# A change to a kernel

A Trainium2 kernel in Tile. Each change is traced through the code before it is run; then its result is given, and at the end why.

## The inputs

From the reference program:

~~~python
kernel_name = 'mk_conv_attn_hybrid_d4_conv_nhwc128_369ff0'
~~~

The reference program's inputs, by name, type and shape:

~~~text
x: float32 [4, 64, 64, 128]
L0_conv_w_in: float32 [128, 512]
L0_conv_conv_w: float32 [3, 3, 1, 256]
L0_conv_conv_b: float32 [256]
L0_conv_w_xproj: float32 [256, 40]
L0_conv_w_dt: float32 [8, 256]
L0_conv_b_dt: float32 [256]
L0_conv_A_log: float32 [256, 16]
L0_conv_D_param: float32 [256]
L0_conv_ln_w: float32 [256]
L0_conv_ln_b: float32 [256]
L0_conv_w_out: float32 [256, 128]
L1_conv_Wf: float32 [128, 128]
L1_conv_bf: float32 [128]
L1_conv_Wi: float32 [128, 128]
L1_conv_bi: float32 [128]
L1_conv_Wd: float32 [128, 128]
L1_conv_bd: float32 [128]
L1_conv_A_real: float32 [64, 7, 7]
L1_conv_A_imag: float32 [64, 7, 7]
L1_conv_B_real: float32 [64, 7, 7]
L1_conv_B_imag: float32 [64, 7, 7]
L2_attn_rotation_params: float32 [16384]
L2_attn_entangle_params: float32 [16384]
L2_attn_Wq: float32 [128, 128]
L2_attn_Wk: float32 [128, 128]
L2_attn_Wv: float32 [128, 128]
L2_ffn_gate_w: float32 [64, 128]
L2_ffn_gate_b: float32 [64]
L2_ffn_weight1: float32 [64, 129, 512]
L2_ffn_weight2: float32 [64, 513, 128]
L3_attn_w_down: float32 [16, 128]
L3_attn_b_down: float32 [16]
L3_attn_in_proj_w: float32 [48, 16]
L3_attn_in_proj_b: float32 [48]
L3_attn_out_proj_w: float32 [16, 16]
L3_attn_out_proj_b: float32 [16]
L3_attn_w_up: float32 [128, 16]
L3_attn_b_up: float32 [128]
L3_attn_gate: float32 [1]
L3_attn_ln_gamma: float32 [128]
L3_attn_ln_beta: float32 [128]
L3_ffn_router_w: float32 [128, 8]
L3_ffn_router_b: float32 [8]
L3_ffn_expert_w: float32 [8, 128, 128]
L3_ffn_expert_b: float32 [8, 128]
~~~

## The kernel

This version passes the check below. Parts that the changes do not touch are left out, as marked.

~~~python
from contextlib import ExitStack
import concourse.bass as bass
from concourse import mybir
from concourse.masks import make_identity
F32 = mybir.dt.float32
U32 = mybir.dt.uint32
AF = mybir.ActivationFunctionType
ALU = mybir.AluOpType
AX = mybir.AxisListType
PSUM = bass.MemoryType.PSUM
DRAM = bass.MemoryType.DRAM
P = 128
B = 4
HW = 64
S = HW * HW
NT = S // P
D = 128
BLK = 512
NBLK = S // BLK
DI = 256
NST = 16
RANK = 8
TC = 64
NCHUNK = S // TC
NH0 = NST // 2
QC = 4
CG = 32
PADW = HW + 2
C = 64
KS = 7
STEPS = 16
UT = 8
E2 = 64
H2 = 512
EG = 4
DK = 16
NH = 4
HD = 4
WIN = 144
STRIDE = 72
HALF = 72
NW = (S - WIN) // STRIDE + 1
COVER = (NW - 1) * STRIDE + WIN
GW = 3
E3 = 8
def tl(pool, shape, tag, dtype=F32, bufs=None):
    return pool.tile(shape, dtype, name=tag, tag=tag, bufs=bufs)
class Common:
    def __init__(self, ctx, tc, cst):
        self.tc, self.nc = tc, tc.nc
        nc = tc.nc
        pool = ctx.enter_context(tc.tile_pool(name="common", bufs=1))
        self.pool = pool
        self.ident = tl(pool, [P, P], "ident")
        make_identity(nc, self.ident)
        self.gmat = tl(pool, [P, P], "gmat")
        nc.sync.dma_start(self.gmat, cst["gmat"])
        self.ones = tl(pool, [P, P], "ones")
        nc.vector.memset(self.ones, 1.0)
        self.eps5 = tl(pool, [P, 1], "eps5")
        nc.vector.memset(self.eps5, 1e-5)
        self.tiny = tl(pool, [P, 1], "tiny")
        nc.vector.memset(self.tiny, 1e-8)
    def rsqrt(self, out, var, tmp):
        nc = self.nc
        nc.scalar.activation(tmp, var, AF.Sqrt, bias=self.eps5[:, 0:1])
        nc.vector.reciprocal(out, tmp)
    def load_transposed(self, dst, src, pool, pp, tag, cols=P):
        nc = self.nc
        rows = src.shape[0]
        w = tl(pool, [P, P], "lt_in")
        nc.sync.dma_start(w[0:rows, 0:cols], src)
        ps = tl(pp, [P, BLK], tag)
        nc.tensor.transpose(ps[0:cols, 0:rows], w[0:rows, 0:cols], self.ident[0:rows, 0:rows])
        nc.vector.tensor_copy(dst, ps[0:cols, 0:rows])
    def transpose4(self, dst, src, pp, tag, act):
        nc = self.nc
        ps = tl(pp, [P, BLK], tag)
        for i in range(4):
            nc.tensor.transpose(ps[:, i * P : (i + 1) * P], src[:, i, :], self.ident)
        if act:
            nc.scalar.copy(dst, ps)
        else:
            nc.vector.tensor_copy(dst, ps)
    def group_norm(self, xT, stats, pool, pp, tag):
# ... lines 86 to 117 left out
            )
def softplus(nc, out, x, u, w):
    nc.scalar.activation(u, u, AF.Exp, scale=-1.0)
    nc.vector.tensor_scalar(w, u, 1.0, None, ALU.add)
    nc.vector.scalar_tensor_tensor(u, w, 1.0, u, ALU.subtract, ALU.subtract)
    nc.scalar.activation(w, w, AF.Ln)
    nc.vector.scalar_tensor_tensor(out, x, 0.0, u, ALU.max, ALU.subtract)
    nc.vector.tensor_tensor(out, out, w, ALU.add)
def layer0(cm, x, W, x1, also, kept):
    tc, nc = cm.tc, cm.nc
    wl = kept.enter_context(tc.tile_pool(name="l0k", bufs=1))
    dr = kept.enter_context(tc.tile_pool(name="l0dram", bufs=2, space=DRAM))
    with ExitStack() as ctx:
        ctx.enter_context(nc.allow_non_contiguous_dma(reason="parameters laid over partitions"))
        wp = ctx.enter_context(tc.tile_pool(name="l0w", bufs=1))
        big = ctx.enter_context(tc.tile_pool(name="l0big", bufs=3))
        tmp = ctx.enter_context(tc.tile_pool(name="l0t", bufs=10))
        t4 = ctx.enter_context(tc.tile_pool(name="l0t4", bufs=4))
        yb = ctx.enter_context(tc.tile_pool(name="l0y", bufs=2))
        p2 = ctx.enter_context(tc.tile_pool(name="l0p2", bufs=2))
        db = ctx.enter_context(tc.tile_pool(name="l0db", bufs=3, space=PSUM))
        pp = ctx.enter_context(tc.tile_pool(name="l0pp", bufs=1, space=PSUM))
        w_in = tl(wp, [P, 4 * P], "w_in")
        nc.sync.dma_start(w_in, W["w_in"])
        w_xp = tl(wp, [P, 2, RANK + 2 * NST], "w_xp")
        nc.sync.dma_start(w_xp, W["w_xproj"].rearrange("(h p) o -> p h o", p=P))
        w_dt = tl(wp, [RANK, DI], "w_dt")
        nc.sync.dma_start(w_dt, W["w_dt"])
        w_out = tl(wl, [P, 2, D], "w_out")
        nc.sync.dma_start(w_out, W["w_out"].rearrange("(h p) o -> p h o", p=P))
        vec = tl(wl, [P, 5, 2], "vec")
        for i, name in enumerate(("conv_b", "b_dt", "D_param", "ln_w", "ln_b")):
            nc.sync.dma_start(vec[:, i, :], W[name].rearrange("(h p) -> p h", p=P))
        A = tl(wp, [P, 2, 2, NH0], "A")
        for p in range(2):
            nc.sync.dma_start(
                A[p * TC : (p + 1) * TC].rearrange("p h g n -> p (h g) n"),
                W["A_log"][:, p * NH0 : (p + 1) * NH0].rearrange("(g d) n -> d g n", d=TC),
            )
        nc.scalar.activation(A, A, AF.Exp)
        nc.vector.tensor_scalar(A, A, -1.0, None, ALU.mult)
        d4 = tl(wp, [P, 2], "d4")
        nc.vector.tensor_scalar(d4, vec[:, 2, :], 4.0, None, ALU.mult)
        avg = tl(wl, [P, P], "avg")
        nc.vector.memset(avg, 1.0 / DI)
        mask = tl(wp, [P, TC], "mask")
        nc.vector.tensor_copy(mask[0:TC, :], cm.ident[0:TC, 0:TC])
        nc.vector.tensor_copy(mask[TC:P, :], cm.ident[TC:P, TC:P][:, ::-1])
        flip = tl(wp, [P, P], "flip")
        nc.vector.memset(flip, 0.0)
        for p in range(2):
            half = slice(p * TC, (p + 1) * TC)
            nc.vector.tensor_copy(flip[half, half], cm.ident[half, half][:, ::-1])
        both = tl(wp, [P, TC], "both")
        nc.vector.tensor_copy(both[0:TC, :], cm.ident[0:TC, 0:TC])
        nc.vector.tensor_copy(both[TC:P, :], cm.ident[TC:P, TC:P])
        cdiag = tl(wp, [3 * CG, 8, 3, CG], "cdiag")
        three = tl(wp, [3 * CG, CG], "three")
        cw = tl(wp, [3 * CG, 3, 8], "cw")
        for dy in range(3):
            rows = slice(dy * CG, (dy + 1) * CG)
            nc.vector.tensor_copy(three[rows], cm.ident[rows, rows])
            for dx in range(3):
                nc.sync.dma_start(
                    cw[rows, dx, :], W["conv_w"][dy, dx, 0].rearrange("(g p) -> p g", p=CG)
                )
        for g in range(8):
            for dx in range(3):
                nc.scalar.activation(
                    cdiag[:, g, dx, :], three, AF.Copy, scale=cw[:, dx, g : g + 1]
                )
        dA = []
        for i in range(2):
            t = tl(wp, [P, QC, 2, NH0, TC], f"dA{i}")
            for c in range(QC):
                nc.vector.memset(t[:, c, :, :, 0:1], 0.0)
            dA.append(t)
        yp = tl(pp, [P, 2, 2, TC], "yp")
        BT = tl(wp, [P, NCHUNK, NST], "BT")
        xc_d = tl(dr, [8, CG, PADW * PADW + 2], "xc_d", bufs=1)
        padded = []
        for i in range(2):
            t = tl(wp, [P, 8, PADW], f"padded{i}")
            nc.vector.memset(t, 0.0)
            padded.append(t)
        for h in range(2):
            frame = xc_d[4 * h : 4 * h + 4].rearrange("g p s -> (g p) s")
            line = padded[h].rearrange("p r w -> p (r w)")
            nc.sync.dma_start(frame[:, 0:PADW], line[:, 0:PADW])
            nc.sync.dma_start(frame[:, (PADW - 1) * PADW :], line[:, 0 : PADW + 2])
        dg_d = tl(dr, [NCHUNK, P, NST * TC], "dg_d", bufs=1)
        img = {}
        def begin(b):
            img[b] = {
                "zs": tl(dr, [P, 2, S], "zs"),
                "dl": tl(dr, [2, P, S], "dl_d"),
                "ct": tl(dr, [NCHUNK, NST, TC], "ct_d"),
                "xT": tl(dr, [2, S, P], "xT_d"),
                "dT": tl(dr, [2, NCHUNK, 2, TC, P], "dT_d"),
                "y0": tl(dr, [P, 2, S], "y0_d"),
                "yr": tl(dr, [P, 2, S], "yr_d"),
            }
        def tokens(b, k, pool=tmp):
            xb = tl(pool, [P, 4, D], "t2k")
            nc.sync.dma_start(
                xb, x[b, k * BLK : (k + 1) * BLK, :].rearrange("(t p) c -> p t c", p=P)
            )
            return xb
        def turned(ps, src):
            for i in range(4):
                nc.tensor.transpose(ps[:, i * P : (i + 1) * P], src[:, i, :], cm.ident)
        def front(b, bank):
            begin(b)
            stats = tl(p2, [P, NBLK, 6], "gn_st", bufs=1)
            xb = tokens(b, 0)
            for k in range(NBLK):
                ps = bank()
                turned(ps, xb)
                nc.vector.bn_stats(stats[:, k, :], ps)
                xb = tokens(b, (k + 1) % NBLK)
                yield
            mv = tl(p2, [P, 2], "gn_mv", bufs=1)
            nc.vector.bn_aggr(mv, stats)
            yield
            pm = bank()
            nc.tensor.matmul(pm[:, 0:1], lhsT=cm.gmat, rhs=mv[:, 0:1], start=True, stop=True)
            gm = tl(p2, [P, 4], "gn_s", bufs=1)
            nc.vector.tensor_copy(gm[:, 0:1], pm[:, 0:1])
            dv = tl(p2, [P, 2], "gn_d", bufs=1)
            nc.vector.tensor_tensor(dv[:, 0:1], mv[:, 0:1], gm[:, 0:1], ALU.subtract)
            nc.vector.scalar_tensor_tensor(
                dv[:, 1:2], dv[:, 0:1], dv[:, 0:1], mv[:, 1:2], ALU.mult, ALU.add
            )
            yield
            pv = bank()
            nc.tensor.matmul(pv[:, 0:1], lhsT=cm.gmat, rhs=dv[:, 1:2], start=True, stop=True)
# ... lines 254 to 259 left out
            for k in range(NBLK):
                cols = slice(k * BLK, (k + 1) * BLK)
                ps = bank()
                turned(ps, xb)
# ... lines 264 to 270 left out
                for i in (2, 3, 0, 1):
# ... lines 272 to 275 left out
                    if i > 1:
                        t = tl(tmp, [P, BLK], "t2k")
                        nc.scalar.activation(t, ps, AF.Silu)
                        nc.sync.dma_start(img[b]["zs"][:, i - 2, cols], t)
                    else:
                        nc.scalar.copy(
                            padded[i][:, :, 1 : HW + 1], ps.rearrange("p (r w) -> p r w", w=HW)
# ... lines 283 to 289 left out
        def shifted(i, pool, tag):
            k, h = divmod(i, 2)
            x3 = [tl(pool, [3 * CG, 2, 8 * PADW], tag) for _ in range(2)]
            for dy in range(3):
                s0 = (8 * k + dy) * PADW
                for i in range(2):
                    nc.sync.dma_start(
                        x3[i][dy * CG : (dy + 1) * CG],
                        xc_d[4 * h + 2 * i : 4 * h + 2 * i + 2, :, s0 : s0 + 8 * PADW]
                        .rearrange("g p s -> p g s"),
                    )
            return x3
        def middle(b, bank, pool, tag, ahead):
            ready = [shifted(i, pool, tag) for i in range(ahead)]
            for k in range(NBLK):
                cols = slice(k * BLK, (k + 1) * BLK)
                xa = []
                for h in range(2):
# ... lines 308 to 328 left out
                    for i in range(4):
                        nc.tensor.transpose(
                            ps[:, i * P : (i + 1) * P], xa[h][:, i * P : (i + 1) * P], cm.ident
                        )
                    t = tl(tmp, [P, 4, P], "t2k")
# ... lines 334 to 338 left out
                ps = bank()
                n = RANK + 2 * NST
                for h in range(2):
                    nc.tensor.matmul(
# ... lines 343 to 350 left out
                nc.sync.dma_start(
                    img[b]["ct"][8 * k : 8 * k + 8].rearrange("c n t -> n c t"),
                    xd[RANK + NST : n, :].rearrange("n (c t) -> n c t", t=TC),
                )
                yield
                ps = bank()
                pb = ps[:, 0 : 8 * NST].rearrange("p (c n) -> p c n", n=NST)
                for c in range(8):
                    for j in range(2):
                        nc.tensor.matmul(
                            pb[j * TC : (j + 1) * TC, c, :],
                            lhsT=xr[0:n, c, :] if j else xd[0:n, c * TC : (c + 1) * TC],
                            rhs=cm.ident[0:n, RANK : RANK + NST], start=True, stop=True,
                        )
                nc.vector.tensor_copy(BT[:, 8 * k : 8 * k + 8, :], pb)
# ... lines 366 to 391 left out
                for h in range(2):
                    t = None
                    for j in range(2):
                        ps = bank()
                        if j == 0:
                            for i in range(4):
                                nc.tensor.transpose(
                                    ps[:, i * P : (i + 1) * P], rs[h][:, i * P : (i + 1) * P],
                                    cm.ident,
                                )
                        else:
                            nc.tensor.matmul(
                                ps, lhsT=flip, rhs=t.rearrange("p t c -> p (t c)"),
# ... lines 405 to 414 left out
        def back(b, bank, tmp=tmp, t4=t4):
            def fetched(k, *names):
                ts = [tl(t4, [P, 2, BLK], "t4k") for _ in names]
                for t, name in zip(ts, names):
                    nc.sync.dma_start(t, img[b][name][:, :, k * BLK : (k + 1) * BLK])
                return ts
            (y0,) = fetched(0, "y0")
            yield
            for k in range(NBLK):
                cols = slice(k * BLK, (k + 1) * BLK)
                xr = tokens(b, k, tmp)
                y, zl = fetched(k, "yr", "zs")
# ... lines 427 to 475 left out
        def place(I):
            u, c = divmod(I, NCHUNK)
            return divmod(u, 2) + (c,)
        def views(t, c):
            return (
                t[:, c * TC : (c + 1) * TC],
                t[:, c::TC],
                t[:, S - (c + 1) * TC : S - c * TC],
                t[:, TC - 1 - c :: TC],
            )
        def load(q):
            b, h, c = place(q * QC)
            cols = slice(c * TC, (c + QC) * TC)
            dp = tl(p2, [P, 2, QC, TC], "dp")
            for p in range(2):
                nc.sync.dma_start(
                    dp[p * TC : (p + 1) * TC].rearrange("p g c t -> p g (c t)"),
                    img[b]["dl"][h, :, cols].rearrange("(g d) t -> d g t", d=TC),
                )
            return {"dp": dp, "dA": dA[q % 2], "h": h}
        def begun(w):
            h, dp = w["h"], w["dp"]
            a0 = tl(p2, [P, QC, 2, NH0], "a0")
            for g in range(2):
                nc.gpsimd.tensor_tensor(
                    a0[:, :, g, :], A[:, h, g, :].unsqueeze(1).to_broadcast([P, QC, NH0]),
                    dp[:, g, :, 0:1].to_broadcast([P, QC, NH0]), ALU.mult,
                )
            w["a0"] = a0
        def decay(w, part):
            for gn in range(4 * part, 4 * part + 4):
                g, n = divmod(gn, NH0)
                nc.scalar.activation(
                    w["dA"][:, :, g, n, 1:], w["dp"][:, g, :, 1:],
                    AF.Exp, scale=A[:, w["h"], g, n : n + 1],
                )
        def fetch(I):
            b, h, c = place(I)
            ct = tl(p2, [P, NH0, TC], "ct", bufs=4)
            for p in range(2):
                nc.sync.dma_start(
                    ct[p * TC : (p + 1) * TC].rearrange("p n t -> p (n t)"),
                    img[b]["ct"][c, p * NH0 : (p + 1) * NH0, :].rearrange("n t -> (n t)")
                    .unsqueeze(0).to_broadcast([TC, NH0 * TC]),
                )
            xo = tl(p2, [P, 2, P], "xo", bufs=3)
            dt = tl(p2, [P, P], "dt", bufs=3)
            nc.sync.dma_start(dt, img[b]["dT"][h, c].rearrange("j r c -> (j r) c"))
            xT = img[b]["xT"][h]
            rows = (
                slice(c * TC, (c + 1) * TC), slice(c, S, TC),
                slice(S - (c + 1) * TC, S - c * TC), slice(TC - 1 - c, S, TC),
            )
            for j in range(2):
                for kp in range(2):
                    nc.sync.dma_start(
                        xo[j * TC : (j + 1) * TC, kp, :], xT[rows[2 * j + kp], :]
                    )
            dg = tl(p2, [P, NST, TC], "dg", bufs=3)
            if h:
                nc.sync.dma_start(dg, dg_d[c].rearrange("p (n t) -> p n t", t=TC))
            inp[I] = {"ct": ct, "xo": xo, "dg": dg, "dt": dt}
        def first(w):
            nc.scalar.activation(w["a0"], w["a0"], AF.Exp)
        def start(I):
            b, h, c = place(I)
            return {"c": c, "h": h, "w": quads[I // QC], **inp.pop(I)}
        def diagonal(q):
            if q["h"]:
                return
            for n in range(NST):
                nc.scalar.activation(
                    q["dg"][:, n, :], mask, AF.Copy, scale=BT[:, q["c"], n : n + 1]
                )
            nc.sync.dma_start(dg_d[q["c"]], q["dg"].rearrange("p n t -> p (n t)"))
        def inputs(q):
            q["du"] = tl(p2, [P, 2, P], "du")
            nc.vector.tensor_tensor(
                q["du"], q["xo"], q["dt"].unsqueeze(1).to_broadcast([P, 2, P]), ALU.mult
            )
        def products(q, kp):
            bs = [tl(db, [P, 2 * NH0, TC], "db") for _ in range(2)]
            for g in range(2):
                for j in range(2):
                    half = slice(j * TC, (j + 1) * TC)
                    for p in range(2):
                        nc.tensor.matmul(
                            bs[j][p * TC : (p + 1) * TC, g * NH0 : (g + 1) * NH0, :],
                            lhsT=q["du"][half, kp, g * TC : (g + 1) * TC],
                            rhs=q["dg"][half, p * NH0 : (p + 1) * NH0, :],
                            start=True, stop=True,
                        )
            return bs
        def scan(I, q, kp, bs, st, old, new):
            c = q["c"]
            us = slice(2 * kp, 2 * kp + 2)
            for j in range(2):
                u = 2 * kp + j
                if c:
                    nc.vector.tensor_tensor(
                        bs[j][:, :, 0], bs[j][:, :, 0], old[:, u, :], ALU.add
                    )
                nc.vector.tensor_tensor_scan(
                    st[:, u].rearrange("p n t -> p (n t)"),
                    q["w"]["dA"][:, c % QC].rearrange("p g n t -> p (g n t)"),
                    bs[j].rearrange("p n t -> p (n t)"),
                    0.0, ALU.mult, ALU.add,
                )
            if c + 1 < NCHUNK:
                nc.gpsimd.tensor_tensor(
                    new[:, us, :], st[:, us, :, TC - 1],
                    quads[(I + 1) // QC]["a0"][:, (c + 1) % QC]
                    .rearrange("p g n -> p (g n)").unsqueeze(1)
                    .to_broadcast([P, 2, 2 * NH0]),
                    ALU.mult,
                )
            sv = st[:, us].rearrange("p j (g n) t -> p (j g) (n t)", g=2)
            nc.gpsimd.tensor_tensor(
                sv, sv,
                q["ct"].rearrange("p n t -> p (n t)").unsqueeze(1)
                .to_broadcast([P, 4, NH0 * TC]),
                ALU.mult,
            )
        def total(I, part):
            b, h, c = place(I)
            st = states[I]
            if part == 0:
                if c % 8 == 0:
                    for i in range(2):
                        ys[i] = tl(yb, [P, 8 * TC], f"yr{i}")
                if c % (NCHUNK // 2) == 0:
                    ys[2] = tl(yb, [P, HW, TC], "yc")
            for n in range(4 * part, 4 * part + 4):
                for p in range(2):
                    nc.tensor.matmul(
                        yp[p * TC : (p + 1) * TC], lhsT=both,
                        rhs=st[:, :, p * NH0 + n, :], start=(n == 0), stop=(n == NH0 - 1),
                    )
            if part == 0:
                return
            r = c % 8
# ... lines 617 to 620 left out
            for j in range(2):
                for kp in range(2):
                    yj = yp[:, kp, j, :]
                    nc.scalar.copy(vs[2 * j + kp], yj[:, ::-1] if j else yj)
            del states[I]
            if r == 7:
                for i, r0 in enumerate((c - 7, NCHUNK - 1 - c)):
                    to = img[b]["yr"][:, h, r0 * TC : (r0 + 8) * TC]
                    if c < NCHUNK // 2:
                        nc.sync.dma_start(to, ys[i])
                    else:
                        nc.gpsimd.dma_start(to, ys[i], accum_op=ALU.add)
            if c % (NCHUNK // 2) == NCHUNK // 2 - 1:
                for r in range(2):
                    rows = slice(r * S // 2, (r + 1) * S // 2)
                    nc.gpsimd.dma_start(
                        img[b]["y0"][:, h, rows],
                        ys[2].rearrange("p r w -> p (r w)")[:, rows], accum_op=ALU.add,
                    )
        def turn_bank():
            return tl(db, [P, BLK], "db")
        def own_bank():
            return tl(pp, [P, BLK], "bg")
        def run(*gens):
            for g in gens:
                yield from g
        for _ in run(front(0, turn_bank), middle(0, turn_bank, t4, "t4k", 2)):
            pass
        N = 2 * B * NCHUNK
        states, quads, inp, ys = {}, {0: load(0), 1: load(1)}, {}, [None] * 3
        carry = None
        begun(quads[0])
        first(quads[0])
        for part in range(4):
            decay(quads[0], part)
        fetch(0)
        fetch(1)
        nxt = start(0)
        diagonal(nxt)
        inputs(nxt)
        beside, clock = None, [0]
        def wait(I):
            while clock[0] < I:
                yield
        engines = {mybir.EngineType.PE, mybir.EngineType.Activation, mybir.EngineType.DVE}
        with tc.manual_schedule(engines=engines):
            for I in range(N):
                b, h, c = place(I)
                clock[0] = I
                if h == 0 and c == 5:
                    gens = [back(b - 1, own_bank) if b else also(
                        padded[0][:, 0:4, 1 : HW + 1], tmp, t4, own_bank
                    )]
                    if b + 1 < B:
                        gens += [
                            front(b + 1, own_bank), wait(I - c + NCHUNK),
                            middle(b + 1, own_bank, t4, "t4k", 2),
                        ]
                    beside = run(*gens)
                if h and c == NCHUNK - QC - 1:
                    for _ in beside:
                        pass
                now, nxt = nxt, None
                if c % QC == QC - 1 and I + QC + 1 < N:
                    quads[I // QC + 2] = load(I // QC + 2)
                if c % QC == 0:
                    quads.pop(I // QC - 1, None)
                w = quads.get(I // QC + 1)
                if I + 2 < N:
                    fetch(I + 2)
                st = tl(big, [P, 4, 2 * NH0, TC], "big")
                states[I] = st
                new = tl(p2, [P, 4, 2 * NH0], "cy")
                if I + 1 < N:
                    nxt = start(I + 1)
                    diagonal(nxt)
                bs = products(now, 0)
                scan(I, now, 0, bs, st, carry, new)
                if I > 1:
                    total(I - 2, 0)
                if beside:
                    next(beside, None)
                if w:
                    if c % QC == 1:
# ... lines 705 to 707 left out
                    decay(w, c % QC)
                bs = products(now, 1)
                if nxt:
                    inputs(nxt)
                scan(I, now, 1, bs, st, carry, new)
                if beside:
                    next(beside, None)
                if I > 1:
                    total(I - 2, 1)
                if beside and h == 0 and c % 4 == 2:
                    next(beside, None)
                carry = new
            for I in range(N - 2, N):
                for part in range(2):
                    total(I, part)
        return lambda bank, tmp, t4: back(B - 1, bank, tmp, t4)
def spectra(cm, W, cst, sp_d, kern, tmp, t4, bank):
# ... lines 725 to 739 left out
    def table(k):
        dft = tl(tmp, [P, BLK], "t2k")
        nc.sync.dma_start(dft, cst["dft"][:, k * BLK : (k + 1) * BLK])
        return dft
    dft = table(0)
    tiny = cm.tiny[:, 0:1]
    for k in range(NBLK):
# ... lines 747 to 776 left out
        nc.vector.tensor_tensor(w[:, 0], w[:, 3], w[:, 0], ALU.mult)
        u, half = divmod(k, 2)
        tok = slice(4 * half, 4 * half + 4)
        nc.sync.dma_start(sp_d[:, u, 0:4, tok].rearrange("p a t c -> p a (t c)"), pl)
        nc.sync.dma_start(sp_d[:, u, 4, tok].rearrange("p t c -> p (t c)"), w[:, 0])
        yield
def recurrence_and_attention(cm, x1, W, V, G, sp_d, x2, xh_d, lg_d, last):
    tc, nc = cm.tc, cm.nc
    with ExitStack() as ctx:
        ctx.enter_context(nc.allow_non_contiguous_dma(reason="parameters laid over partitions"))
        wp = ctx.enter_context(tc.tile_pool(name="rw", bufs=1))
        wcat = tl(wp, [P, 3, P], "wcat")
        bcat = tl(wp, [P, 3, P], "bcat")
        for i, name in enumerate(("f", "i", "d")):
            nc.sync.dma_start(wcat[:, i, :], W["W" + name])
            nc.sync.dma_start(bcat[:, i, :], W["b" + name].unsqueeze(0).to_broadcast([P, P]))
        nc.vector.tensor_scalar(bcat[:, 0, :], bcat[:, 0, :], 2.0, None, ALU.add)
        wq = tl(wp, [P, P], "wq")
        wk = tl(wp, [P, P], "wk")
# ... lines 796 to 804 left out
        with tc.tile_pool(name="rwp", bufs=2) as lp, tc.tile_pool(
            name="rwps", bufs=2, space=PSUM
        ) as pp:
            foldT = tl(lp, [P, P], "foldT", bufs=1)
            neg = tl(lp, [1, P], "neg", bufs=1)
            nc.vector.memset(neg, -1.0)
            nc.vector.tensor_copy(foldT, cm.ident)
            nc.sync.dma_start(foldT[P - 1 : P, 0 : P - 1], neg[:, 0 : P - 1])
            nc.vector.memset(foldT[:, P - 1 : P], 0.0)
            def product(dst, lhsT, rhs):
                ps = tl(pp, [P, BLK], "mm")
                nc.tensor.matmul(ps[:, 0:P], lhsT=lhsT, rhs=rhs, start=True, stop=True)
                nc.vector.tensor_copy(dst, ps[:, 0:P])
# ... lines 818 to 820 left out
            ):
                a, b, c = [tl(lp, [P, P], f"lw{i}") for i in range(3)]
                cm.load_transposed(a, V[pre].rearrange("(d e) -> d e", e=D), lp, pp, "mm")
                cm.load_transposed(b, V[name], lp, pp, "mm")
                product(c, a, b)
                product(dst, foldT, c)
# ... lines 827 to 830 left out
            b = tl(lp, [P, P], "lw1")
            cm.load_transposed(b, V["Wv"], lp, pp, "mm")
            product(wv[:, 0:D], foldT, b)
            nc.vector.tensor_copy(wv[:, D : D + 1], cm.ident[:, P - 1 : P])
            cm.load_transposed(gwT, G["gate_w"], lp, pp, "mm")
        bp = ctx.enter_context(tc.tile_pool(name="rb", bufs=2))
        up = ctx.enter_context(tc.tile_pool(name="ru", bufs=1))
        p2 = ctx.enter_context(tc.tile_pool(name="r2", bufs=2))
        ep = ctx.enter_context(tc.tile_pool(name="re", bufs=3))
        qk = ctx.enter_context(tc.tile_pool(name="rqk", bufs=4, space=PSUM))
        avp = ctx.enter_context(tc.tile_pool(name="rav", bufs=2, space=PSUM))
        bg = ctx.enter_context(tc.tile_pool(name="rbg", bufs=1, space=PSUM))
        dr = ctx.enter_context(tc.tile_pool(name="rdram", bufs=2, space=DRAM))
        img = {}
        def free_bank():
            return tl(qk, [P, BLK], "qk")
        def own_bank():
            return tl(bg, [P, BLK], "bg")
        def block_bank():
            return tl(bg, [P, BLK], "blk")
        def rows(a, b, k):
            return a[b, k * BLK : (k + 1) * BLK, :].rearrange("(t p) c -> p t c", p=P)
        def turned(ps, src):
            for i in range(4):
                nc.tensor.transpose(ps[:, i * P : (i + 1) * P], src[:, i, :], cm.ident)
        def inverse_root(out, var):
            nc.vector.tensor_scalar(out, var, 1e-5, None, ALU.add)
            nc.gpsimd.tensor_tensor(
                out, out, qrow[:, P - 1 : P].to_broadcast([P, out.shape[1]]), ALU.pow
            )
        def query(b, k, bank):
            cols = slice(k * BLK, (k + 1) * BLK)
            ps = bank()
            xT = img[b]["xT"][:, cols]
# ... lines 865 to 876 left out
        def prepare(b, bank):
            me = img[b] = {
                "x": tl(bp, [P, NT, D], "x"), "xT": tl(bp, [P, S], "xT"),
                "nk": tl(bp, [P, NT], "nk"), "t": tl(dr, [1, S, D], "t"), "a": {},
            }
            stats = tl(up, [P, NBLK, 6], "gn_st")
# ... lines 883 to 915 left out
            for i in range(2):
                nc.vector.tensor_scalar(
                    both[:, i, :], cm.ident, gm[:, 2 + i : 3 + i], None, ALU.mult
                )
            yield
# ... lines 921 to 932 left out
        def unit(b, u, bank, gm, both):
            me = img[b]
            us = slice(u * UT, (u + 1) * UT)
            sh = [P, UT, 2, C]
            xt = tl(p2, [P, UT, D], "xt")
# ... lines 938 to 965 left out
            def fl(a):
                return a.rearrange("p t r c -> p (t r c)")
            def fh(a):
                return a.rearrange("p t c -> p (t c)")
            def rc(a):
                return a.rearrange("p t (r c) -> p t r c", c=C)
            fg, ig, h = [rc(z[:, i]) for i in range(3)]
            xn, t1, t2 = [tl(up, sh, n) for n in ("xn", "t1", "t2")]
            def tt(out, a, b, op):
                nc.vector.tensor_tensor(out, a, b, op)
                return out
# ... lines 977 to 983 left out
            yield
            nc.vector.tensor_scalar(fl(t2), fl(t1), 1.0, None, ALU.add)
            yield
            yield
# ... lines 988 to 1000 left out
            def both2(a):
                return a.unsqueeze(2).to_broadcast(sh)
# ... lines 1003 to 1017 left out
            yield
            def half(tag):
                return tl(up, [P, UT, C], tag)
            def stt(out, a, x, b, op0, op1):
                nc.vector.scalar_tensor_tensor(fh(out), fh(a), x, fh(b), op0, op1)
                return out
            def square(out, a):
                nc.scalar.activation(fh(out), fh(a), AF.Square)
                return out
            fr, fi = fg[:, :, 0, :], fg[:, :, 1, :]
            de = tt(half("de"), fr, fi, ALU.mult)
            tt(de, de, n2, ALU.mult)
            yield
            tr = tt(half("tr"), fr, fi, ALU.add)
            tt(tr, tr, ar, ALU.mult)
            yield
            trq = square(half("trq"), tr)
            deq = square(half("deq"), de)
            b1 = stt(half("b1"), tr, 1.0, de, ALU.add, ALU.mult)
            yield
            tt(t1, inp, both2(ar), ALU.mult)
# ... lines 1039 to 1042 left out
            yield
            tr2 = stt(half("tr2"), de, -2.0, trq, ALU.mult, ALU.add)
            tr2q = square(half("tr2q"), tr2)
            de4 = square(half("de4"), deq)
            yield
            p1 = stt(trq, tr, 1.0, trq, ALU.add, ALU.add)
# ... lines 1049 to 1055 left out
            tr4q = square(deq, tr4)
            pm = tt(half("pm"), tr, tr2, ALU.mult)
            yield
            qm = tt(tr2, tr2, de, ALU.add)
# ... lines 1060 to 1075 left out
            yield
            bs = tt(tr, tr, be, ALU.mult)
            tt(bs, bs, al, ALU.subtract)
            yield
            tt(bs, bs, p1, ALU.mult)
            stt(be, b1, 1.0, be, ALU.subtract, ALU.mult)
            yield
            tt(bs, bs, be, ALU.subtract)
            yield
            tt(t1, t1, fg, ALU.mult)
# ... lines 1086 to 1088 left out
            yield
            tt(t1, t1, both2(bs), ALU.mult)
            yield
            tt(inp, inp, xt.rearrange("p t (r c) -> p t r c", c=C), ALU.add)
# ... lines 1093 to 1121 left out
            for i in range(2):
                k = 2 * u + i
                cols = slice(k * BLK, (k + 1) * BLK)
                ps = bank()
                turned(ps, x[:, 4 * k : 4 * k + 4, :])
# ... lines 1127 to 1131 left out
                for j in range(4):
                    tok = slice(j * P, (j + 1) * P)
                    nc.tensor.matmul(
                        ps[:, tok], lhsT=me["xT"][:, cols][:, tok], rhs=wk, start=True, stop=True
# ... lines 1136 to 1144 left out
                yield
            nc.vector.tensor_scalar(me["nk"][:, us], me["nk"][:, us], -1.0, None, ALU.mult)
            yield
        def finish(b, k):
# ... lines 1149 to 1172 left out
        def gate(b, k):
# ... lines 1174 to 1198 left out
            yield
            half = slice(b % 2 * E2, (b % 2 + 1) * E2)
            ps = block_bank()
            nc.tensor.matmul(ps[half, :], lhsT=gwT, rhs=xhT, start=True, stop=True)
            lg = tl(p3, [P, BLK], "lg")
            nc.scalar.activation(lg[half, :], ps[half, :], AF.Identity, bias=gb[half, :])
            nc.sync.dma_start(lg_d[half, b // 2, k * BLK : (k + 1) * BLK], lg[half, :])
            yield
        with ExitStack() as l0:
            tmp = l0.enter_context(tc.tile_pool(name="rl2k", bufs=5))
            t4 = l0.enter_context(tc.tile_pool(name="rl4k", bufs=4))
            turn = [0]
            def either_bank():
                turn[0] += 1
                return own_bank() if turn[0] % 2 else block_bank()
            rest = last(either_bank, tmp, t4)
            for i, _ in enumerate(prepare(0, free_bank)):
                if i % 2:
                    next(rest, None)
            for _ in rest:
                pass
        p3 = ctx.enter_context(tc.tile_pool(name="r3", bufs=2))
        NP = NT // 2
        seq = [(b, k, p) for b in range(B) for k in range(NBLK) for p in range(NP)]
        avs, res, es, done = {}, {}, {}, {}
        own, side = None, iter(())
        def scores(g):
            b, k, p = seq[g]
# ... lines 1227 to 1239 left out
        def steps(*gens):
            for s in gens:
                yield from s
        engines = {mybir.EngineType.PE, mybir.EngineType.Activation, mybir.EngineType.DVE}
        with tc.manual_schedule(engines=engines):
            scores(0)
# ... lines 1246 to 1248 left out
            for g, (b, k, p) in enumerate(seq):
                if k == 0 and p == 0:
                    own = prepare(b + 1, own_bank) if b + 1 < B else iter(())
                if p == 0:
                    for _ in side:
# ... lines 1254 to 1265 left out
                    avs[b, k] = tl(avp, [P, BLK], "av")
                if p == NP - 3 and k == NBLK - 1:
                    for _ in own:
                        pass
                if g + 2 < len(seq):
                    scores(g + 2)
                next(own, None)
                if g + 2 < len(seq):
                    nc.scalar.activation(es[g + 2], es[g + 2], AF.Exp)
                next(own, None)
                e = es.pop(g)
                for j in range(2):
# ... lines 1278 to 1282 left out
                    if j == 0 or p % 2:
                        next(own, None)
                next(side, None)
            for _ in steps(finish(*seq[-1][0:2]), gate(*seq[-1][0:2])):
                pass
def experts(cm, W, xa, xh_d, lg_d, x2):
    tc, nc = cm.tc, cm.nc
    NC2 = H2 // P
    with ExitStack() as ctx:
        ctx.enter_context(nc.allow_non_contiguous_dma(reason="small rows"))
        wl = ctx.enter_context(tc.tile_pool(name="xwl", bufs=5))
        wp = ctx.enter_context(tc.tile_pool(name="xw", bufs=1))
        mm = ctx.enter_context(tc.tile_pool(name="xmm", bufs=6, space=PSUM))
        acc = ctx.enter_context(tc.tile_pool(name="xacc", bufs=2, space=PSUM))
        dr = ctx.enter_context(tc.tile_pool(name="xdram", bufs=1, space=DRAM))
# ... lines 1298 to 1319 left out
        AHEAD = 5
# ... lines 1321 to 1323 left out
        with tc.tile_pool(name="xb", bufs=1) as bp, tc.tile_pool(name="x2", bufs=2) as p2:
            for pr in range(2):
# ... lines 1326 to 1331 left out
                nc.vector.reciprocal(sm[:, 2:3], sm[:, 1:2])
                nc.vector.tensor_scalar(lg, lg, sm[:, 2:3], None, ALU.mult)
                top = tl(p2, [P, 8], "top")
                nc.vector.max(top, lg)
# ... lines 1336 to 1339 left out
                for k in range(NBLK):
# ... lines 1341 to 1349 left out
                    cm.transpose4(
                        wT.rearrange("p a c -> p (a c)"),
                        lg[:, k * BLK : (k + 1) * BLK].rearrange("p (a c) -> p a c", c=P),
                        mm, "mm", act=True,
                    )
                    for j in range(4):
                        for i in range(2):
                            half = slice(i * E2, (i + 1) * E2)
                            nc.tensor.matmul(
                                po[half, 0:D], lhsT=wT[:, j, half], rhs=xs[i][:, j, :],
                                start=(4 * k + j == 0), stop=(4 * k + j == NT - 1),
                            )
                pe = tl(p2, [P, D], "pe")
                nc.scalar.copy(pe, po[:, 0:D])
                ps = tl(mm, [P, BLK], "mm")
                nc.tensor.transpose(ps[:, 0:P], pe, cm.ident)
                nc.vector.tensor_copy(
                    pooled[:, :, 2 * pr : 2 * pr + 2],
                    ps[:, 0:P].rearrange("p (i e) -> p e i", e=E2),
                )
        oe_d = tl(dr, [B, E2, D], "oe_d")
        oute = tl(wp, [P, 2, D], "oute")
        with tc.tile_pool(name="xh", bufs=3) as hp:
            for e0 in range(0, E2, EG):
                w1, w2, b1 = ready.pop(0)
                ph = tl(mm, [P, H2], "mm")
                for j in range(EG):
                    nc.tensor.matmul(
# ... lines 1378 to 1384 left out
                hT = tl(hp, [P, NC2, P], "hT")
                cm.transpose4(hT.rearrange("p c h -> p (c h)"), hh, mm, "mm", act=False)
                po = tl(acc, [P, BLK], "acc")
                for c in range(NC2):
                    for j in range(EG):
                        col = slice(32 * j, 32 * j + 32)
                        nc.tensor.matmul(
                            po[col, 0:D], lhsT=hT[:, c, col], rhs=w2[:, j, c, :],
# ... lines 1393 to 1405 left out
        with tc.tile_pool(name="xt", bufs=6) as tp:
            for b in range(B):
                half = slice((b % 2) * E2, (b % 2 + 1) * E2)
                for k in range(NBLK):
                    t = tl(tp, [P, 4, D], "t")
                    nc.sync.dma_start(
                        t, xa[b, k * BLK : (k + 1) * BLK, :].rearrange("(t p) c -> p t c", p=P)
                    )
                    ps = tl(mm, [P, 4, D], "mm")
                    for i in range(4):
                        tok = slice((4 * k + i) * P, (4 * k + i + 1) * P)
                        nc.tensor.matmul(
                            ps[:, i, :], lhsT=wt[half, b // 2, tok], rhs=oute[half, b // 2, :],
                            start=True, stop=True,
                        )
# ... lines 1421 to 1424 left out
def layer3(cm, W, M, cst, x2, out):
    tc, nc = cm.tc, cm.nc
    R = DK + 1
    G = 4
    NM = (NW + G - 1) // G
    QC = 96
    QN = 2 * WIN // QC
    with ExitStack() as ctx:
        ctx.enter_context(nc.allow_non_contiguous_dma(reason="parameters laid over partitions"))
        wp = ctx.enter_context(tc.tile_pool(name="cw", bufs=1))
        bp = ctx.enter_context(tc.tile_pool(name="cb", bufs=1))
        p2 = ctx.enter_context(tc.tile_pool(name="c2", bufs=2))
        tp = ctx.enter_context(tc.tile_pool(name="ct", bufs=2))
        qp = ctx.enter_context(tc.tile_pool(name="cq", bufs=2))
        ep = ctx.enter_context(tc.tile_pool(name="ce", bufs=10))
        sp = ctx.enter_context(tc.tile_pool(name="cs", bufs=2, space=PSUM))
        pp = ctx.enter_context(tc.tile_pool(name="cp", bufs=2, space=PSUM))
        op = ctx.enter_context(tc.tile_pool(name="co", bufs=1, space=PSUM))
        xp = ctx.enter_context(tc.tile_pool(name="cx", bufs=1, space=PSUM))
        dr = ctx.enter_context(tc.tile_pool(name="cdram", bufs=2, space=DRAM))
        wdT = tl(wp, [P, DK], "wdT")
        cm.load_transposed(wdT, W["w_down"], p2, pp, "mm")
        bdn = tl(wp, [P, DK], "bdn")
        nc.sync.dma_start(bdn, W["b_down"].unsqueeze(0).to_broadcast([P, DK]))
# ... lines 1449 to 1466 left out
        SQ = S // 4
        at = tl(wp, [P, SQ], "at")
# ... lines 1469 to 1523 left out
        def own_bank():
            return tl(xp, [P, BLK], "x")
        def shared_bank():
            return tl(pp, [P, BLK], "mm")
        def free_bank():
            return tl(sp, [P, 2, BLK], "s")[:, 0, :]
        def rows(a, b, k):
            return a[b, k * BLK : (k + 1) * BLK, :].rearrange("(t p) c -> p t c", p=P)
        def block(a, b, k, tag="tin"):
            t = tl(tp, [P, 4, D], tag)
            nc.sync.dma_start(t, rows(a, b, k))
            return t
# ... lines 1536 to 1551 left out
        def normalise(dst, src, rs):
            for i in range(4):
                nc.scalar.activation(
                    dst[:, i, :], src[:, i, :], AF.Identity,
                    bias=rs[:, 1, i : i + 1], scale=rs[:, 0, i : i + 1],
                )
        def turned4(ps, src):
            for i in range(4):
                nc.tensor.transpose(ps[:, i * P : (i + 1) * P], src[:, i, :], cm.ident)
# ... lines 1561 to 1615 left out
                def three():
                    return bank()[:, 0 : GW * WIN].rearrange("p (m q) -> p m q", q=WIN)
# ... lines 1618 to 1819 left out
        NB = NBLK // 2
        NTH = NT // 2
        def chosen(b, bank):
            me = img[b]
            for half in range(2):
                yield from some(me["t"], b, NB * half, bank)
# ... lines 1826 to 1933 left out
        AHEAD = 4
        LAST = B * NM
        light, heavy = [], []
        def step(todo):
            while todo:
                try:
                    next(todo[0])
                    return
                except StopIteration:
                    todo.pop(0)
        def passed(b, bank):
            yield from back(b, bank)
            if b + 1 < B:
                heavy.append(chosen(b, own_bank))
        def last():
            for half in range(2):
                while img[B - 1].get("done", 0) < NB * (half + 1):
                    yield
                yield from some(img[B - 1]["t"], B - 1, NB * half, free_bank)
# ... lines 1953 to 1995 left out
def hybrid_kernel(tc, I, cst, out):
    def part(prefix):
        return {k[len(prefix) :]: v for k, v in I.items() if k.startswith(prefix)}
    nc = tc.nc
    x = I["x"].rearrange("b r w c -> b (r w) c")
    out = out.rearrange("b r w c -> b (r w) c")
    with ExitStack() as ctx:
        cm = Common(ctx, tc, cst)
        dram = ctx.enter_context(tc.tile_pool(name="x1", bufs=1, space=DRAM))
        x1 = tl(dram, [B, S, D], "x1")
        sp_d = tl(dram, [P, NT // UT, 5, UT, C], "sp_d")
        def also(*a):
            return spectra(cm, part("L1_conv_"), cst, sp_d, *a)
# ... lines 2009 to 2020 left out
_INS = (
# ... lines 2022 to 2034 left out
_OUT = (B, HW, HW, D)
def _constants():
    import numpy as np
    gmat = np.kron(np.eye(P // 4), np.full((4, 4), 0.25)).astype(np.float32)
    iota = np.tile(np.arange(E3, dtype=np.float32), (P, 1))
# ... lines 2040 to 2049 left out
def kernel(**inputs):
# ... lines 2051 to 2055 left out
    arrays, I, cst = {}, {}, {}
    for group, names in ((I, {n: inputs[n] for n in _INS}), (cst, _constants())):
        for name, a in names.items():
            a = np.ascontiguousarray(a)
            arrays[f"in_{name}"] = a
            group[name] = nc.dram_tensor(
                f"in_{name}", a.shape, mybir.dt.from_np(a.dtype), kind="ExternalInput"
            ).ap()
    out = nc.dram_tensor("out_0", _OUT, F32, kind="ExternalOutput").ap()
# ... lines 2065 to 2069 left out
~~~

## The check

Each version is built for the chip and then run in the instruction-level simulator with its race detector on. The run must end, and the outputs must be finite and agree with the reference within bounds. A version can fail by a data race, a semaphore race, a deadlock, NaN or inf, wrong values, a read of memory that it has not written, or a refusal by the build. The simulator fills memory that was never written with NaN and refuses most reads of bytes that still belong to an earlier tile. Tile gives a tile its slot at its first write; tiles of one tag take their slots in the order in which the code first writes them, while other ready work may be reordered; a deadlock over slots is found when the kernel is built.

## Change 1, to the kernel above

~~~diff
--- before.py
+++ after.py
@@ -24,6 +24,7 @@
 NCHUNK = S // TC
 NH0 = NST // 2
 QC = 4
+QR = 32
 CG = 32
 PADW = HW + 2
 C = 64
@@ -160,9 +161,11 @@
         nc.vector.tensor_scalar(d4, vec[:, 2, :], 4.0, None, ALU.mult)
         avg = tl(wl, [P, P], "avg")
         nc.vector.memset(avg, 1.0 / DI)
-        mask = tl(wp, [P, TC], "mask")
-        nc.vector.tensor_copy(mask[0:TC, :], cm.ident[0:TC, 0:TC])
-        nc.vector.tensor_copy(mask[TC:P, :], cm.ident[TC:P, TC:P][:, ::-1])
+        mask = tl(wp, [P, QR], "mask")
+        for r in range(4):
+            rows = slice(r * QR, (r + 1) * QR)
+            part = cm.ident[rows, rows]
+            nc.vector.tensor_copy(mask[rows, :], part[:, ::-1] if r > 1 else part)
         flip = tl(wp, [P, P], "flip")
         nc.vector.memset(flip, 0.0)
         for p in range(2):
@@ -205,7 +208,7 @@
             line = padded[h].rearrange("p r w -> p (r w)")
             nc.sync.dma_start(frame[:, 0:PADW], line[:, 0:PADW])
             nc.sync.dma_start(frame[:, (PADW - 1) * PADW :], line[:, 0 : PADW + 2])
-        dg_d = tl(dr, [NCHUNK, P, NST * TC], "dg_d", bufs=1)
+        dg_d = tl(dr, [NCHUNK, P, NST * QR], "dg_d", bufs=1)
         img = {}
         def begin(b):
             img[b] = {
@@ -531,9 +534,9 @@
                     nc.sync.dma_start(
                         xo[j * TC : (j + 1) * TC, kp, :], xT[rows[2 * j + kp], :]
                     )
-            dg = tl(p2, [P, NST, TC], "dg", bufs=3)
+            dg = tl(p2, [P, NST, QR], "dg", bufs=3)
             if h:
-                nc.sync.dma_start(dg, dg_d[c].rearrange("p (n t) -> p n t", t=TC))
+                nc.sync.dma_start(dg, dg_d[c].rearrange("p (n t) -> p n t", t=QR))
             inp[I] = {"ct": ct, "xo": xo, "dg": dg, "dt": dt}
         def first(w):
             nc.scalar.activation(w["a0"], w["a0"], AF.Exp)
@@ -553,18 +556,33 @@
             nc.vector.tensor_tensor(
                 q["du"], q["xo"], q["dt"].unsqueeze(1).to_broadcast([P, 2, P]), ALU.mult
             )
+        def after(later, earlier):
+            tc.add_manual_dep(
+                later.ins, earlier.ins.name,
+                mybir.DependencyInfo(
+                    mybir.DependencyClass.Sync, mybir.DependencyReason.ANTI
+                ),
+                reason="row groups of one bank",
+            )
         def products(q, kp):
             bs = [tl(db, [P, 2 * NH0, TC], "db") for _ in range(2)]
-            for g in range(2):
-                for j in range(2):
-                    half = slice(j * TC, (j + 1) * TC)
-                    for p in range(2):
-                        nc.tensor.matmul(
-                            bs[j][p * TC : (p + 1) * TC, g * NH0 : (g + 1) * NH0, :],
-                            lhsT=q["du"][half, kp, g * TC : (g + 1) * TC],
-                            rhs=q["dg"][half, p * NH0 : (p + 1) * NH0, :],
-                            start=True, stop=True,
-                        )
+            mm = None
+            for half in range(2):
+                for i in range(8):
+                    j, r, p = i // 4, i // 2 % 2, i % 2
+                    g = r ^ half
+                    rows = slice((2 * j + r) * QR, (2 * j + r + 1) * QR)
+                    t0 = (r ^ j) * QR
+                    prev, mm = mm, nc.tensor.matmul(
+                        bs[j][
+                            p * TC : (p + 1) * TC, g * NH0 : (g + 1) * NH0, t0 : t0 + QR
+                        ],
+                        lhsT=q["du"][rows, kp, g * TC : (g + 1) * TC],
+                        rhs=q["dg"][rows, p * NH0 : (p + 1) * NH0, :],
+                        start=True, stop=True,
+                    )
+                    if half and i == 0:
+                        after(mm, prev)
             return bs
         def scan(I, q, kp, bs, st, old, new):
             c = q["c"]
~~~

### Trace

1. The diff, hunk by hunk.
- Hunk 1 adds `QR = 32`.
- Hunk 2 shrinks `mask` (pool `wp`) from [128, 64] to [128, 32], written by four VectorE copies of 32×32 blocks of `cm.ident`, reversed for r = 2, 3.
- Hunk 3 shrinks the DRAM tile `dg_d` to [64, 128, 512].
- Hunk 4 shrinks `dg` (pool `p2`, `bufs=3`) to [128, 16, 32] and reloads it with `t=QR`.
- Hunk 5 adds `after` and rewrites `products`: 16 matmuls with K = 32 instead of 8 with K = 64, into the two PSUM tiles `bs[j]` (tag "db", pool `db`, 3 slots), plus one manual Sync edge.

2. `mask`. The copies cover rows 0:32, 32:64, 64:96 and 96:128, so all 128 partitions are written before `diagonal` reads them. Input and output start on the same partition. For r = 2, `mask[64+s, c]` is 1 at c = 31−s. `diagonal` writes `q["dg"][:, n, :]`, [128, 32], from `mask`, [128, 32]: the shapes agree. The store `q["dg"].rearrange("p n t -> p (n t)")` is 16·32 = 512 wide and matches `dg_d[c]`; the reload at h = 1 reads the same 512. All three tiles only shrink.

3. Values. Old j = 0: row s lands in column t = s. New j = 0, r = 1: rows 32:64, `t0 = (1 ^ 0) * 32` = 32, so row 32+s lands in column 32+s. Old j = 1: row 64+s lands in column 63−s. New j = 1, r = 0: rows 64:96, t0 = 32, column 32 + 31 − s = 63−s. New j = 1, r = 1: row 96+s', s = 32+s', t0 = 0, column 31−s' = 63−s. The rows dropped from each contraction met zeros of the old mask, so the products are the same numbers.

4. Coverage and banks. `bs[j]` is [128, 16, 64] fp32, 4096 bytes per partition, two banks of 2048 bytes. `g * NH0 : (g + 1) * NH0` is 8·64·4 = 2048 bytes, so g selects the bank. With `g = r ^ half`:
- half 0: i = 0, 1: bs0 bank 0, rows 0:32, t0 0. i = 2, 3: bs0 bank 1, rows 32:64, t0 32. i = 4, 5: bs1 bank 0, rows 64:96, t0 32. i = 6, 7: bs1 bank 1, rows 96:128, t0 0.
- half 1: i = 0, 1: bs0 bank 1, rows 0:32, t0 0. i = 2, 3: bs0 bank 0, rows 32:64, t0 32. i = 4, 5: bs1 bank 1, rows 64:96, t0 32. i = 6, 7: bs1 bank 0, rows 96:128, t0 0.
Each (j, g, p, t0) appears once, so all of both tiles is written before `scan` reads it. Each output holds 8·32 = 256 columns inside one bank.

5. `start=True` on the second writer of a bank. The Trainium skill, page "PSUM — Partial Sum Buffer", states that the first-matmul flag clears the written-bits of the bank on the quadrants written and leaves the data. Every matmul here is `start=True, stop=True`, and no matmul accumulates later; the add onto `bs[j][:, :, 0]` is a VectorE instruction. The columns from half 0 therefore survive half 1.

6. Operand legality. `lhsT` and `rhs` both use `rows`, starting at 0, 32, 64 or 96; the output starts at partition 0 or 64 with M = 64. The Trainium skill, page "TensorE: Matmul & The Clock Gate", requires the row tile position to follow the operands' start partition and the column position the output's, at 0/32/64/96, which these meet. `rhs` is 8×32 contiguous elements of `dg`, N = 256.

7. Do two row tiles write one bank at once? The PSUM page also states that writes from different row tiles of one tiling mode into one bank × quadrant collide unless software synchronises them. Within a half, step 4 gives four row groups in four different banks; the pairs p = 0, 1 share a row group and use different quadrants. Across halves every bank changes row group: bs0 bank 0 goes from rows 0:32 to 32:64, and so on. These pairs sit inside one tile at disjoint columns; only `after(mm, prev)` orders them.

8. The edge. `if half and i == 0` fires once per call, with `mm` the first matmul of half 1 and `prev` the value from half 0, i = 7. The class is `Sync`, so the later matmul is held until that one completes. The TensorE page of step 6 states that matmuls start and end in program order, which is why one increment on the last of a group suffices: completion of i = 7 implies i = 0 to 6 are complete, and half 1's i = 1 to 7 start after its i = 0. This needs the queue to keep code order. `products` is called only inside `tc.manual_schedule(engines=engines)`, whose set includes PE; its name and use point to issue in code order. The argument order, later instruction then earlier name, differs in wording from "from, to", but the class name ANTI and the parameter names do not settle it; taken reversed, a kept code order would give a cycle, and nothing printed shows that reading.

9. Slot rotation. Trip I = 0: kp 0 takes slots a, b; kp 1 takes slot c and then a once the scan of bs0 has released it; trip 1 continues b, c, a, b; a middle trip and trip 511 repeat the pattern of period three. First writes are bs0 at i = 0 and bs1 at i = 4 of half 0, in code order. A new need appears: bs1 must have its slot before bs0 is complete, since bs0 finishes in half 1. The old loop had the same need, `for g` outside `for j` writing bs1 before bs0's g = 1. Counted directly: kp 1's bs0 takes the free third slot, its bs1 needs the slot of kp 0's bs0, whose scan depends only on kp 0's matmuls, `dA`, `carry` and `st`, all issued earlier. No cycle forms.

10. Across calls. A reused slot is first written only after its release, which follows the VectorE scan, which follows all matmuls into that tile. A new row group thus never meets the old tile's writer in a bank. `total` writes `yp` and the side work writes "bg", separate tiles in pool `pp`; lines 617 to 620 and the side generators are partly left out and are untouched.

11. Removed block: the eight old matmuls carried no explicit waits. Their reads of `du` and `dg` are replaced by reads that Tile tracks per tile, after `inputs` and `diagonal` or the reload.

12. Weighing. Shapes, coverage and values close in steps 2 to 5, legality in step 6, slots in step 9. The riskiest new access is half 1 writing a bank from another row group than half 0 did; `after(mm, prev)` closes it, given in-order matmul completion. The residual doubts are whether the detector extends the one edge to all sixteen matmuls, and the builder's reading of the edge. The forecast is a pass.

Verdict before the run: it passes the check (chance of passing: 70 in 100).

### Result

The version failed with a data race.

~~~text
PsumBankConflict: PSUM bank conflict (core 0): PE WRITE(db_1820) and the earlier PE WRITE(db_1820) both use PSUM bank 3, partitions 0-31, and nothing orders them: the earlier instruction is PE instruction #597 and engine PE is only synchronized with PE instructions through #594. PSUM collision: two Tensor Engine matmuls from different row tiles (stationary operands at SBUF partitions 32 and 0, tiling mode 32x64) write the same PSUM bank quadrant (partitions 0-63 and 0-63) without ordering. The PE array runs different row tiles of one tiling mode concurrently; on trn2 this is NRT error 1004 (PSUM_COLLISION) at 4 or more fp32 columns per matmul and silently wrong sums at 1-2 columns.
Prior Instruction I-1824 :  PE Matmult out=[dt.float32@db_1820_set+544:[[1024, 64], [64, 8], [1, 32]]] in=[dt.float32@dg_1757_set+16384:[[512, 32], [1, 256]], dt.float32@du_1786_set+8256:[[256, 32], [1, 64]]] start_tensor_calc=True stop_tensor_calc=True tile_size=(32, 64) tile_position=(32, 0) 
Current Instruction I-1830 :  PE Matmult out=[dt.float32@db_1820_set+512:[[1024, 64], [64, 8], [1, 32]]] in=[dt.float32@dg_1757_set:[[512, 32], [1, 256]], dt.float32@du_1786_set+64:[[256, 32], [1, 64]]] start_tensor_calc=True stop_tensor_calc=True tile_size=(32, 64) tile_position=(0, 0) 
~~~

## Trying a fix

The current instruction I-1830 writes `db_1820_set+512` from partition 0. That is `half` 1, `i == 0`: `bs[0]`, second bank, `t0` 0. The earlier I-1824, PE #597, writes `+544` from row tile 32: `half` 0, `i == 2`. Step 8 trusted `after(mm, prev)` on exactly that current instruction, yet PE is synchronized only through #594, before this call. The PE-to-PE edge thus gave no completion wait, likely because Tile leaves two TensorE instructions to queue order. The change set this off by splitting each bank over two row tiles. A repair must make half 1 wait until half 0's last matmul completes. A VectorE read of that matmul's output can carry the wait; beginning half 1 in the bank just read makes the bank tracking demand it too.

~~~diff
--- before.py
+++ after.py
@@ -567,12 +567,14 @@
         def products(q, kp):
             bs = [tl(db, [P, 2 * NH0, TC], "db") for _ in range(2)]
-            mm = None
             for half in range(2):
+                if half:
+                    seen = tl(p2, [P, 1], "seen")
+                    probe = nc.vector.tensor_copy(seen, bs[1][:, NH0, 0:1])
                 for i in range(8):
-                    j, r, p = i // 4, i // 2 % 2, i % 2
+                    j, r, p = i // 4 ^ half, i // 2 % 2, i % 2
                     g = r ^ half
                     rows = slice((2 * j + r) * QR, (2 * j + r + 1) * QR)
                     t0 = (r ^ j) * QR
-                    prev, mm = mm, nc.tensor.matmul(
+                    mm = nc.tensor.matmul(
                         bs[j][
                             p * TC : (p + 1) * TC, g * NH0 : (g + 1) * NH0, t0 : t0 + QR
@@ -583,5 +585,5 @@
                     )
                     if half and i == 0:
-                        after(mm, prev)
+                        after(mm, probe)
             return bs
         def scan(I, q, kp, bs, st, old, new):
~~~

The copy reads the column that `i` 6 and 7 of half 0 wrote on all 128 partitions, so it waits for both. Half 1 now starts with `bs[1]`, bank 1, which waits for the copy; the rest follow in queue order. Coverage stays complete, and `seen` fits in space that `dg` gave up. Earlier scans precede the copy, so no cycle appears. The remaining doubts are the explicit edge to a VectorE instruction and the never-read tile; a pass is likely. Chance of passing: 84 in 100.

The patched version passed the check.

The run confirms that with the VectorE copy between the halves the check finds no race; the patched version was not run on a chip. The patch cures the fault: half 1 starts only after half 0's last matmul completes. The try's "must" asked for more than the rule does: each matmul of half 1 has to wait only for the half 0 writers of its own bank and quadrants. In the patched order the two come to the same, since half 1 begins in bank 1 of `bs[1]`, which `i` 6 and 7 of half 0 wrote. It gives up overlap between the halves, which `after` was meant to forbid anyway, and adds a copy to each call. The explicit edge and the new bank order were not tested alone, so neither is proven necessary.

## Why change 1 failed

The rule comes from the Trainium skill, page "PSUM — Partial Sum Buffer", and the message agrees: different row tiles of one tiling mode must not write one bank × quadrant at the same time unless software synchronises them. Why the `Sync` edge gave no completion wait is not shown; likely an edge between two PE instructions yields queue order only.

The passing kernel was safe because each bank of `bs[j]` was written from one `half` of rows alone.

A chip would likely be harmed too: these matmuls write 256 columns, and error 1004 starts at 4.

The trace in hindsight. Step 7 found the hazard, but its claim that `after(mm, prev)` orders these pairs is false: the message says that nothing orders them. Step 8 closed it wrongly: "The class is `Sync`, so the later matmul is held until that one completes." It assumed that a manual edge between two PE matmuls becomes a completion wait. No printed line shows one, and the printed parts of the passing kernel contain no `add_manual_dep` to support it. `products` had no drain or other-engine wait between the halves; the patched version puts a VectorE read there. For these pairs, in-order completion helps only once a wait or an explicit drain exists.

Step 12 repeated the error: it said `after(mm, prev)` closes the hazard. Its residual doubts were whether the detector extends the edge "to all sixteen matmuls" and the builder's reading of the edge; the conflict came at the edge's own matmul. Step 8 also called ANTI a class name; it is the `DependencyReason`. The bank table of step 4 matches the message's offsets. The trace named no second fault.

To carry over. When a change makes two row tiles of one tiling mode write one PSUM bank × quadrant, check that something makes PE wait for completion between them, such as a wait on another engine's read of the earlier output. A manual `Sync`/`ANTI` edge between the two matmuls gave no such wait here.
